# A change to a kernel

A Trainium2 kernel in raw Bass. Each change is traced through the code before it is run; then its result is given, and at the end why.

## The inputs

From the reference program:

~~~python
kernel_name = 'mk_recurrent_d1_jaxref_r4_57a778'
~~~

The reference program's inputs, by name, type and shape:

~~~text
L0_attn_x: float32 [16, 512, 256]
L0_attn_ln0_w: float32 [256]
L0_attn_ln0_b: float32 [256]
L0_attn_ln1_w: float32 [256]
L0_attn_ln1_b: float32 [256]
L0_attn_ln2_w: float32 [256]
L0_attn_ln2_b: float32 [256]
L0_attn_time_decay: float32 [256]
L0_attn_time_first: float32 [256]
L0_attn_tmk: float32 [256]
L0_attn_tmv: float32 [256]
L0_attn_tmr: float32 [256]
L0_attn_Wk: float32 [256, 256]
L0_attn_Wv: float32 [256, 256]
L0_attn_Wr: float32 [256, 256]
L0_attn_Wo: float32 [256, 256]
L0_attn_cmk: float32 [256]
L0_attn_cmr: float32 [256]
L0_attn_Wfk: float32 [1024, 256]
L0_attn_Wfr: float32 [256, 256]
L0_attn_Wfv: float32 [256, 1024]
L0_ffn_Wg: float32 [256, 8]
L0_ffn_W1: float32 [8, 256, 512]
L0_ffn_W2: float32 [8, 512, 256]
~~~

## The kernel

This version passes the check below. Parts that the changes do not touch are left out, as marked.

~~~python
from contextlib import ExitStack
import concourse.bass as bass
from concourse import mybir
F32 = mybir.dt.float32
I32 = mybir.dt.int32
ALU = mybir.AluOpType
ACT = mybir.ActivationFunctionType
# ... lines 8 to 17 stand in the diff
        self.eng, self.sem, self.per_run, self.run, self.waited = eng, sem, per_run, run, waited
        self.k = 0
    def then(self, ins):
        ins.then_inc(self.sem, 1)
        self.k += 1
        return self.k
    def wait(self, k=None):
        self.eng.wait_ge(self.sem, self.run * self.per_run + (self.k if k is None else k))
        if not isinstance(self.run, int):
            self.eng.sem_inc(self.waited)
    def end(self):
        assert self.k == self.per_run, (self.k, self.per_run)
def rwkv_times_moe(nc, x, xT, vec, ln0_w, ln0_b, WkT, WvT, WrT, WoT, WfkT, WfrT, WfvT, Wg, W1, W2,
                   consts, tile_iota, token_ids, pad_rows, sorted_list, xs_rows, out):
    T, C = x.shape
    SEQ = 512
    NB = T // SEQ
    CH = C // P
    J = SEQ // P
    NTILE = T // P
    HID = WfkT.shape[1]
    HC = HID // P
    E, _, F = W1.shape
    FK = F // P
    CAP = max(1, T // E)
# ... lines 43 to 51 stand in the diff
        def sem(name):
            return ctx.enter_context(nc.semaphore(name))
        s_ring = sb("s_ring", [P, 4 * J * C])
        vecs = sb("vecs", [P, CH, len(PARAMS)])
        V = {n: i for i, n in enumerate(PARAMS)}
        wneg = sb("wneg", [P, CH])
        uneg = sb("uneg", [P, CH])
        w0_bc = sb("w0_bc", [P, C])
        b0_bc = sb("b0_bc", [P, C])
        cst = sb("cst", [P, 5, P])
        ident, esum, eprefix, prefix, ones = (cst[:, i, :] for i in range(5))
        stats0 = sb("stats0", [P, NTILE, 2])
        info = sb("info", [P, NTILE, 4])
        place = sb("place", [P, NTILE], I32)
        expert_at = sb("expert_at", [1, NT], I32)
        stats_cur = sb("stats_cur", [P, J, 2])
        place_cur = sb("place_cur", [P, LT], I32)
        info_cur = sb("info_cur", [P, LT, 4], I32)
        bnst = sb("bnst", [P, J, 6])
        mv1 = sb("mv1", [P, J, 2])
        mv2 = sb("mv2", [P, J, 2])
        cf1 = sb("cf1", [P, 2, J])
        cf2 = sb("cf2", [P, 2, J])
        lnw1 = sb("lnw1", [P, 2, J])
        lnw2 = sb("lnw2", [P, 2, J])
        minus_half = sb("minus_half", [P, NTILE])
        ARENA = 33800
        arena = sb("arena", [P, ARENA])
        at = [0]
        def part(n):
            at[0] += n
            assert at[0] <= ARENA
            return arena[:, at[0] - n:at[0]]
        first_dead = at[0]
        mixA = part(3 * CH * SEQ).rearrange("p (m c t) -> p m c t", m=3, c=CH)
        dmix = part(CH * SEQ).rearrange("p (c t) -> p c t", c=CH)
# ... lines 88 to 93 left out
        pp = part(SEQ + 1)
        aa = part(SEQ + 1)
        bb = part(SEQ + 1)
        att = part(CH * SEQ).rearrange("p (c t) -> p c t", c=CH)
        hT = part(CH * (SEQ + 1)).rearrange("p (c t) -> p c t", c=CH)
        moe_end = at[0]
        hn = part(J * C).rearrange("p (j c) -> p j c", j=J)
        x_in = part(J * C).rearrange("p (j c) -> p j c", j=J)
# ... lines 102 to 104 left out
        wk, wv, wr, wo, wfr = (part(CH * C).rearrange("p (k n) -> p k n", k=CH) for _ in range(5))
        wfk = part(CH * HID).rearrange("p (k n) -> p k n", k=CH)
        wfv = part(HC * C).rearrange("p (k n) -> p k n", k=HC)
        DESK = 10240
        desk = sb("desk", [P, DESK])
        xa = [desk[:, i * 1024:(i + 1) * 1024].rearrange("p (j c) -> p j c", j=J) for i in range(2)]
        xta = [desk[:, 2048 + i * 1024:3072 + i * 1024].rearrange("p (k t) -> p k t", k=CH) for i in range(2)]
        ra = 4096
        NE = NTILE * E
# ... lines 114 to 118 left out
        logits, probs, work, pexp, selT, oneT, win, mask8 = (routing() for _ in range(8))
        small = routing(8 * NTILE)
        mvA = routing(2 * NTILE)
        wg_sb = routing(CH * E)
        wgc = routing(CH * E)
        erev = routing(E)
        gate = routing(NTILE)
        reset = routing(NE)
        ids_sb = routing(NTILE).bitcast(I32)
        tiny = routing(64)
# ... lines 129 to 133 left out
        def ring(n, depth):
            rc[0] += n * depth
            assert rc[0] <= moe_end
            return [arena[:, rc[0] - n * (d + 1):rc[0] - n * d] for d in range(depth)]
        rows = ring(2 * C, RING)
        xn_t = ring(C, 2)
        xnT = [a.rearrange("p (k t) -> p k t", k=CH) for a in ring(C, 2)]
        w1_t = [a.rearrange("p (k f) -> p k f", k=CH) for a in ring(CH * F, 2)]
        hT_t = [a.rearrange("p (f t) -> p f t", f=FK) for a in ring(F, 2)]
        th_t = ring(C, 2)
        out_t = ring(C, RING)
        list_sb = sb("list_sb", [P, NT, 4], I32)
        row_idx = [sb(f"row_idx{i}", [P, 1], I32) for i in range(RING)]
        info_t = [sb(f"info_t{i}", [P, 4], I32) for i in range(RING)]
        psT = ctx.enter_context(nc.psum_tensor("psT", [P, 2, 512], F32))
# ... lines 149 to 156 stand in the diff
        h1_ready mix1_step mix1_done proj_done kvr_ready wkv_step pre_done exp_done att_done o_done
        x2_done ln2_step ln2_stats cf2_ready hn2_ready tr2_done h2_ready mix2_step mix2_done
        kf_done relu_done sq_done fr_done sigf_done kv_done s_done s_step rstd1_step rstd2_step
# ... lines 160 to 162 left out
        S = {n: sem(n) for n in names}
        def tile_row(b):
            return s_ring[:, ds((b & 3) * (J * C), J * C)]
        def wait_run(eng, s, value):
            eng.wait_ge(s, value)
            if not isinstance(value, int):
                eng.sem_inc(S["waited"])
        xT_k = xT.rearrange("(k p) t -> p k t", p=P)
        xrows = x.rearrange("(n p) c -> p n c", p=P)
        xs_store = xs_rows.rearrange("(n p) c -> p n c", p=P)
        y_ps = [psM[:, 2, 0:C], psR[:, 0:C]]
        def steps(eng, step):
            for t in range(-3, RING):
                step(t, t % RING, t // RING)
            with eng.Fori(1, NT // RING - 1) as g:
                for i in range(RING):
                    step(RING * g + i, i, g)
            for t in range(NT - RING, NT):
                step(t, t % RING, t // RING)
# ... lines 182 to 210 stand in the diff
                wait_run(sp, S["x0_ready"], b)
                wait_run(sp, S["x_out"], b * 16)
            def store_s(b):
# ... lines 214 to 223 stand in the diff
                wait_run(sp, S["s_out"], (b - 3) * 16)
                load_x(b)
                store_s(b - 3)
            sp.wait_ge(S["routed"], 1)
            for e in range(E):
                sp.dma_start(w2_sb.rearrange("p (e k f) -> p e k f", e=E, k=FK)[:, e],
                             W2[e].rearrange("(k p) f -> p k f", p=P)).then_inc(S["w2_in"], 16)
            store_s(NB - 3)
            sp.wait_ge(S["mix2_done"], 2 * NB)
            for e in range(E):
                sp.dma_start(w1_sb.rearrange("p (e k f) -> p e k f", e=E, k=CH)[:, e],
                             W1[e].rearrange("(k p) f -> p k f", p=P)).then_inc(S["w1_in"], 16)
            store_s(NB - 2)
            sp.wait_ge(S["list_scattered"], 16 * NTILE)
            sp.dma_start(list_sb[:].rearrange("p n w -> p (n w)"),
                         sorted_list.rearrange("(p n) w -> p (n w)", p=P)).then_inc(S["list_in"], 16)
            store_s(NB - 1)
        @block.gpsimd
# ... lines 242 to 276 stand in the diff
                st = Steps(pool, S[step], 2, b, S["waited"])
                wait_run(pool, S[stats], b + 1)
                pool.tensor_scalar(lnw[:, 0], mv[:, :, 1], EPS, 1.0, ALU.add, ALU.mult)
                st.then(pool.tensor_scalar(lnw[:, 1], mv[:, :, 0], -1.0, 0.0, ALU.mult, ALU.add))
                st.wait()
                st.then(pool.tensor_tensor(cf[:, 0], lnw[:, 0], minus_half[:, 0:J], ALU.pow))
                st.wait()
                pool.tensor_tensor(cf[:, 1], lnw[:, 1], cf[:, 0], ALU.mult).then_inc(S[ready], 1)
                st.end()
            def rstd1(b):
                rstd(b, "ln1_stats", mv1, lnw1, cf1, "rstd1_step", "cf1_ready")
            def rstd2(b):
                rstd(b, "ln2_stats", mv2, lnw2, cf2, "rstd2_step", "cf2_ready")
            def round_(b, listing=False, ahead=True):
                if ahead:
                    rstd1(b + 1)
# ... lines 293 to 300 stand in the diff
                round_(b, True)
            round_(NB - 1, True, False)
            add_to_list(NB)
# ... lines 304 to 313 left out
            pool.wait_ge(S["mix2_done"], 2 * NB)
# ... lines 315 to 318 left out
            pool.wait_ge(S["x_out"], 16 * NB)
            pool.wait_ge(S["s_out"], 16 * NB)
            for t in range(RING):
                gather(t, t)
            with pool.Fori(0, NT // RING - 1) as g:
# ... lines 324 to 328 left out
            for i in range(RING):
                pool.wait_ge(S[f"rows_out{i}"], 16 * (NT // RING))
        @block.scalar
# ... lines 332 to 339 stand in the diff
                if not (isinstance(b, int) and b < 2):
                    wait_run(act, S["tr2_done"], b - 1)
                for j in range(J):
                    ins = act.activation(hn[:, j], x_in[:, j], ACT.Identity,
                                         scale=stats_cur[:, j, 0:1], bias=stats_cur[:, j, 1:2])
                ins.then_inc(S["x0_ready"], 1)
            def norm(b, cf, cf_ready, ready):
                wait_run(act, S[cf_ready], b + 1)
                xs = tile_row(b)
                for j in range(J):
                    ins = act.activation(hn[:, j], xs[:, j * C:(j + 1) * C], ACT.Identity,
                                         scale=cf[:, 0, j:j + 1], bias=cf[:, 1, j:j + 1])
                ins.then_inc(S[ready], 1)
            def affine(b, tr_done, w, bias, ready):
                wait_run(act, S[tr_done], b + 1)
                for c in range(CH):
                    act.activation(hT[:, c, 1:SEQ + 1], psT[:, c, :], ACT.Identity,
                                   scale=vecs[:, c, V[w]:V[w] + 1], bias=vecs[:, c, V[bias]:V[bias] + 1]
                                   ).then_inc(S[ready], 1)
# ... lines 359 to 380 left out
            def exps(b, c):
                act.wait_ge(S["pre_done"], b * CH + (c + 1))
                act.activation(E1[c], E1[c], ACT.Exp).then_inc(S["exp_done"], 1)
                act.activation(E2[c], E2[c], ACT.Exp, scale=-1.0).then_inc(S["exp_done"], 1)
# ... lines 385 to 397 left out
                                   ACT.Tanh, scale=0.5).then_inc(S["sigf_done"], 1)
            def relus(b, lo, hi):
                for h in range(lo, hi):
# ... lines 401 to 407 stand in the diff
                if ffn:
                    relus(b - 1, 2, 4)
                exps(b, 1)
# ... lines 411 to 416 stand in the diff
                    sigmoid_fr(b - 1)
                if ahead:
                    norm1(b + 1)
                    affine1(b + 1)
                norm2(b)
                affine2(b)
                if ahead:
                    take_kvr(b + 1)
            norm0(0)
            norm1(0)
# ... lines 427 to 433 stand in the diff
            square(NB - 1, HC - 1)
            sigmoid_fr(NB - 1)
            def xn(t, i, g):
# ... lines 437 to 441 left out
                act.activation(xn_t[i % 2], rows[i][:, 0:C], ACT.Identity, scale=nf[:, 2:3], bias=nf[:, 3:4]
# ... lines 443 to 460 left out
                if not isinstance(t, int) or t >= 0:
                    tanh(t, i)
# ... lines 463 to 498 stand in the diff
                    ins = pe.matmul(psR[:, 1:2], eprefix, tiny[:, 6:7], start=True, stop=True)
                elif point == 1:
                    for j in range(J):
                        ins = pe.transpose(psR[:, j * P:(j + 1) * P], oneT[:, j * P:(j + 1) * P], ident)
                elif point == 2:
                    ins = pe.matmul(psR[:], prefix, pexp, start=True, stop=True)
                else:
                    ins = pe.matmul(psR[:], ones, pexp, start=True, stop=True)
                ins.then_inc(S["route_pe"], 1)
            nothing = lambda b, point: None
            def turn(b, ready, done):
                wait_run(pe, S[ready], b + 1)
# ... lines 511 to 514 left out
            def turn1(b):
                if not (isinstance(b, int) and b < 2):
                    wait_run(pe, S["h2_ready"], CH * b - CH)
                turn(b, "hn1_ready", "tr1_done")
            def turn2(b):
                wait_run(pe, S["h1_ready"], CH * b + 2 * CH) if not (isinstance(b, int) and b == NB - 1) else None
                turn(b, "hn2_ready", "tr2_done")
            def project(b):
                for m, w in enumerate((wk, wv, wr)):
                    pe.wait_ge(S["mix1_done"], 3 * b + (m + 1))
                    for c in range(CH):
                        u = m * CH + c
                        if u >= 3:
                            pe.wait_ge(S["kvr_ready"], b * (3 * CH) + (u - 2))
                        elif not (isinstance(b, int) and b == 0):
                            if u == 0:
                                wait_run(pe, S["kvr_ready"], b * (3 * CH))
                                if not (isinstance(b, int) and b == 1):
                                    wait_run(pe, S["sigf_done"], 2 * b - 2)
                            else:
                                wait_run(pe, S["x2_done"], b)
                        for k in range(CH):
                            ins = pe.matmul(psM[:, u % 3, :], w[:, k, c * P:(c + 1) * P], mixA[:, m, k, :],
                                            start=(k == 0), stop=(k == CH - 1))
                        ins.then_inc(S["proj_done"], 1)
# ... lines 540 to 549 left out
            def hidden(b, extra, rnd):
                wait_run(pe, S["mix2_done"], 2 * b + 1)
                for h in range(HC):
                    if h < 3:
                        if isinstance(b, int) and b == NB - 1:
                            pe.wait_ge(S["x2_done"], NB)
                            pe.wait_ge(S["sigf_done"], 2 * NB - 2)
# ... lines 557 to 584 left out
            def round_(b, extra, ffn=True, ahead=True):
                if ffn:
                    hidden(b - 1, extra, b)
                    receptance(b - 1)
                    extra(b, 1)
                    channel_out(b - 1, 0)
                    channel_out(b - 1, 1)
                else:
                    extra(b, 0)
                    extra(b, 1)
                project_out(b)
                if ahead:
                    turn1(b + 1)
                extra(b, 2)
                if ffn:
                    channel_out(b - 1, 2)
                    channel_out(b - 1, 3)
                turn2(b)
# ... lines 603 to 616 stand in the diff
            receptance(NB - 1)
            for j in range(J):
                channel_out(NB - 1, j)
            def turn_x(t, i):
# ... lines 621 to 623 left out
                for k in range(CH):
                    ins = pe.transpose(psT[:, i % 2, k * P:(k + 1) * P], xn_t[i % 2][:, k * P:(k + 1) * P], ident)
# ... lines 626 to 635 left out
            def mlp_out(t, i):
# ... lines 637 to 641 left out
                for f in range(FK):
                    ins = pe.matmul(y_ps[i % 2], hT_t[i % 2][:, f, :], w2_sb[:, ds(w + f * C, C)],
# ... lines 644 to 651 left out
                    mlp_out(t, i)
            pe.wait_ge(S["w2_in"], 16 * E)
# ... lines 654 to 670 stand in the diff
                wait_run(v, S["a_stats"], b + 1)
                for j in range(J):
                    ins = v.bn_aggr(mv1[:, j], bnst[:, j])
                st.then(ins)
                st.wait()
# ... lines 676 to 736 stand in the diff
                    st.then(v.tensor_tensor(t_f, t_f, kept, ALU.max))
                st.wait()
# ... lines 739 to 752 stand in the diff
                assert R.k == R_COUNTS, R.k
                R.then(v.tensor_tensor_scan(win, ones[:, 0:1].to_broadcast([P, SEQ]), work, 0.0, ALU.mult, ALU.add))
            def select():
                v.wait_ge(S["route_pe"], 1)
                R.then(v.tensor_scalar(tiny[:, 7:8], psR[:, 0:1], -1.0, float(CAP), ALU.mult, ALU.add))
                R.wait()
                R.then(v.tensor_tensor(tiny[:, 8:9], tiny[:, 7:8], psR[:, 1:2], ALU.subtract))
                R.wait()
                R.then(v.scalar_tensor_tensor(win, win, tiny[:, 8:9], work, ALU.is_le, ALU.mult))
                R.wait()
                R.then(v.tensor_tensor(oneT, oneT, win, ALU.add))
                assert R.k == R_SEL, R.k
# ... lines 765 to 795 left out
            def place_tokens():
# ... lines 797 to 832 left out
                R.then(v.scalar_tensor_tensor(place[:], sm(4), float(NT), sm(5), ALU.mult, ALU.add))
                R.then(v.tensor_scalar(info[:, :, 1:2].rearrange("p t o -> p (t o)"), gate, 0.5, None, ALU.mult))
                tw3 = tw[0:1, :].rearrange("p (n e) -> p n e", e=E)
                R.then(v.tensor_tensor(tw3, iota_sb[0:1, :].rearrange("p (n o) -> p n o", o=1).to_broadcast([1, NT, E]),
                                       c8(3)[0:1, :].rearrange("p (o e) -> p o e", o=1).to_broadcast([1, NT, E]), ALU.is_ge))
                R.wait()
                R.then(v.tensor_reduce(win[0:1, 0:NT], tw3, AX_X, ALU.add))
                R.wait()
                R.then(v.tensor_scalar(expert_at[:], win[0:1, 0:NT], float(E - 1), float(CH * F), ALU.min, ALU.mult))
                R.wait()
                v.tensor_copy(tiny[:, 60:61], tiny[:, 0:1]).then_inc(S["routed"], 1)
                R.end()
            nothing = lambda b, point: None
            def list_part(b):
# ... lines 847 to 855 stand in the diff
                    wait_run(v, S["x0_ready"], b)
                v.tensor_copy(stats_cur[:].rearrange("p j s -> p (j s)"),
                              stats0[:].rearrange("p t s -> p (t s)")[:, ds(b * (2 * J), 2 * J)]
                              ).then_inc(S["fetched"], 1)
            def moments(b, mv, st, ready):
                xs = tile_row(b)
                for j in range(J):
                    ins = v.bn_stats(bnst[:, j], xs[:, j * C:(j + 1) * C])
                st.then(ins)
                st.wait()
                for j in range(J):
                    ins = v.bn_aggr(mv[:, j], bnst[:, j])
                ins.then_inc(S[ready], 1)
            def embed(b):
                st = Steps(v, S["embed_step"], 3, b, S["waited"])
# ... lines 871 to 878 left out
            def mix(b, ready, step, outs, done):
                st = Steps(v, S[step], 1, b, S["waited"])
                for c in range(CH):
                    v.wait_ge(S[ready], CH * b + (c + 1))
# ... lines 883 to 936 left out
            def wkv(b, extra):
                st = Steps(v, S["wkv_step"], 14, b, S["waited"])
# ... lines 939 to 946 left out
            def residual1(b):
                st = Steps(v, S["ln2_step"], 1, b, S["waited"])
# ... lines 949 to 954 left out
            def residual2(b):
                st = Steps(v, S["s_step"], 1, b, S["waited"])
# ... lines 957 to 963 left out
                st.end()
            def round_(b, extra, ffn=True, ahead=True, listing=False):
                if ahead:
                    fetch(b + 1)
                wkv(b, extra)
                if ahead:
                    embed(b + 1)
                extra(b, 2)
                residual1(b)
                if ahead:
                    mix1(b + 1)
                extra(b, 3)
                if ffn:
                    residual2(b - 1)
# ... lines 978 to 990 stand in the diff
            round_(NB - 1, nothing, ahead=False, listing=True)
            list_part(NB)
            residual2(NB - 1)
            def take_index(t, i):
                src = list_sb[:, t, 0:1] if isinstance(t, int) else list_sb[:, ds(t, 1), 0:1].rearrange("p n w -> p (n w)")
                v.tensor_copy(row_idx[i][:], src).then_inc(S["idx_ready"], 1)
            def take_info(t, i, g):
                if not (isinstance(t, int) and t < RING):
                    wait_run(v, S[f"rows_out{i}"], g * 16)
                src = list_sb[:, t, :] if isinstance(t, int) else list_sb[:, ds(t, 1), :].rearrange("p n w -> p (n w)")
                v.tensor_copy(info_t[i][:], src).then_inc(S["info_ready"], 1)
            def mlp_input(t, i):
                src = expert_at[0:1, t:t + 1] if isinstance(t, int) else expert_at[0:1, ds(t, 1)]
# ... lines 1004 to 1010 left out
            def combine(t, i, g):
                st = Steps(v, S["combine_step"], 2, t, S["waited"])
# ... lines 1013 to 1019 left out
                v.tensor_tensor(out_t[i], th, rows[i][:, 0:C], ALU.add).then_inc(S["combined"], 1)
# ... lines 1021 to 1037 left out
def kernel(**inputs):
# ... lines 1039 to 1043 left out
    T, C = x.shape
    E = a["L0_ffn_Wg"].shape[1]
    names = dict(ln1_w="ln1_w", ln1_b="ln1_b", ln2_w="ln2_w", ln2_b="ln2_b", decay="time_decay",
                 first="time_first", tmk="tmk", tmv="tmv", tmr="tmr", cmk="cmk", cmr="cmr")
    p = np.arange(P)
    same = p[:, None] % E == p[None, :] % E
    consts = np.concatenate([
# ... lines 1051 to 1077 left out
~~~

## The check

Each version is built for the chip and then run in the instruction-level simulator with its race detector on. The run must end, and the outputs must be finite and agree with the reference within bounds. A version can fail by a data race, a semaphore race, a deadlock, NaN or inf, wrong values, a read of memory that it has not written, or a refusal by the build. The simulator fills memory that was never written with NaN and refuses most reads of bytes that still belong to an earlier tile.

## Change 1, to the kernel above

~~~diff
--- before.py
+++ after.py
@@ -8,10 +8,12 @@
 AX_X = mybir.AxisListType.X
 ds = bass.ds
 P = 128
-BIT_ROUNDS = 8
-LIST_ROUND = BIT_ROUNDS + 1
+ROUTER_ROUNDS = 3
+BIT_ROUND = 4
+SELECT_ROUND = BIT_ROUND + 7
+LIST_ROUND = SELECT_ROUND + 1
 RING = 6
-R_PEXP, R_COUNTS, R_SEL, R_ONEHOT, R_KEPT, R_ALL = 7, 10, 15, 27, 28, 51
+R_PEXP, R_COUNTS, R_SEL, R_ONEHOT, R_KEPT, R_ALL = 9, 13, 18, 30, 31, 54
 PARAMS = ["ln1_w", "ln1_b", "ln2_w", "ln2_b", "decay", "first", "tmk", "tmv", "tmr", "cmk", "cmr"]
 class Steps:
     def __init__(self, eng, sem, per_run, run, waited):
@@ -43,9 +45,9 @@
     EPS = 1e-5
     NT = sorted_list.shape[0] // P
     NCH = NTILE // J
-    LT = NTILE // (NB - LIST_ROUND + 1)
+    LT = -(-NTILE // (NB - LIST_ROUND + 1))
     assert CH == 2 and J == 4 and E * NCH == P and NT >= NTILE + E - 1 and NT % RING == 0
-    assert LT * (NB - LIST_ROUND + 1) == NTILE and 4 * BIT_ROUNDS >= 30
+    assert NB == 4 * (ROUTER_ROUNDS + 1) and BIT_ROUND == ROUTER_ROUNDS + 1
     with ExitStack() as ctx:
         def sb(name, shape, dt=F32):
             return ctx.enter_context(nc.sbuf_tensor(name, shape, dt))
@@ -149,8 +151,8 @@
         psM = ctx.enter_context(nc.psum_tensor("psM", [P, 3, 512], F32))
         psKV = ctx.enter_context(nc.psum_tensor("psKV", [P, 2, 512], F32))
         psR = ctx.enter_context(nc.psum_tensor("psR", [P, 512], F32))
-        names = """waited params_in consts_in xa_in0 xa_in1 xta_in0 xta_in1 weights_in wg_in halved
-        a_step a_stats logits_done logits_kept wg_mean wg_ready decay_exp pool_const
+        names = """waited params_in consts_in xa_in0 xa_in1 xta_in0 xta_in1 weights_in proj_w_in wg_in halved
+        a_step a_stats logits_done logits_kept wg_mean wg_ready decay_exp pool_const columns_set
         var_ready pow_ready bit_step bit_counted bit_summed route_step route_pe route_exp_in route_exp_out
         probs_turned routed pads_out list_cur list_scattered list_in w1_in w2_in
         x_in x_out s_out fetched x0_ready embed_step ln1_stats cf1_ready hn1_ready tr1_done
@@ -182,29 +184,40 @@
         block = ctx.enter_context(nc.Block())
         @block.sync
         def _(sp):
+            def load_tokens(n):
+                if n >= 2:
+                    sp.wait_ge(S["a_stats"], n - 1)
+                sp.dma_start(xa[n % 2], xrows[:, n * J:(n + 1) * J, :]).then_inc(S[f"xa_in{n % 2}"], 16)
+            def load_channels(n):
+                if n >= 2:
+                    sp.wait_ge(S["logits_done"], n - 1)
+                sp.dma_start(xta[n % 2], xT_k[:, :, n * SEQ:(n + 1) * SEQ]).then_inc(S[f"xta_in{n % 2}"], 16)
+            def load_weights(ready, *pairs):
+                for w_sb, w_dram in pairs:
+                    sp.dma_start(w_sb, w_dram.rearrange("(k p) n -> p k n", p=P)).then_inc(S[ready], 16)
+            load_tokens(0)
+            load_tokens(1)
+            sp.dma_start(x_in, xrows[:, 0:J, :]).then_inc(S["x_in"], 16)
             sp.dma_start(vecs[:], vec.rearrange("(c p) n -> p c n", p=P)).then_inc(S["params_in"], 16)
+            sp.dma_start(w0_bc[:], ln0_w.partition_broadcast(P)).then_inc(S["params_in"], 16)
+            sp.dma_start(b0_bc[:], ln0_b.partition_broadcast(P)).then_inc(S["params_in"], 16)
+            load_tokens(2)
+            load_tokens(3)
+            sp.dma_start(cst[:], consts[:, 0:5 * P].rearrange("p (i q) -> p i q", i=5)).then_inc(S["consts_in"], 16)
+            load_weights("proj_w_in", (wk, WkT), (wv, WvT), (wr, WrT))
             sp.dma_start(wg_sb.rearrange("p (k e) -> p k e", k=CH),
                          Wg.rearrange("(k p) e -> p k e", p=P)).then_inc(S["wg_in"], 16)
-            sp.dma_start(cst[:], consts[:, 0:5 * P].rearrange("p (i q) -> p i q", i=5)).then_inc(S["consts_in"], 16)
+            load_channels(0)
+            load_channels(1)
+            load_weights("weights_in", (wo, WoT), (wfv, WfvT), (wfk, WfkT), (wfr, WfrT))
             sp.dma_start(erev, consts[:, 5 * P:5 * P + E]).then_inc(S["consts_in"], 16)
             sp.dma_start(iota_sb[0:1, :], tile_iota).then_inc(S["consts_in"], 16)
             sp.dma_start(ids_sb, token_ids).then_inc(S["consts_in"], 16)
-            sp.dma_start(w0_bc[:], ln0_w.partition_broadcast(P)).then_inc(S["params_in"], 16)
-            sp.dma_start(b0_bc[:], ln0_b.partition_broadcast(P)).then_inc(S["params_in"], 16)
-            for i in range(2):
-                sp.dma_start(xa[i], xrows[:, i * J:(i + 1) * J, :]).then_inc(S[f"xa_in{i}"], 16)
-                sp.dma_start(xta[i], xT_k[:, :, i * SEQ:(i + 1) * SEQ]).then_inc(S[f"xta_in{i}"], 16)
-            with sp.Fori(1, NB // 2) as g:
-                for i in range(2):
-                    sp.wait_ge(S["a_stats"], 2 * g + (i - 1))
-                    sp.dma_start(xa[i], xrows[:, ds(g * (2 * J) + i * J, J), :]).then_inc(S[f"xa_in{i}"], 16)
-                    sp.wait_ge(S["logits_done"], 2 * g + (i - 1))
-                    sp.dma_start(xta[i], xT_k[:, :, ds(g * (2 * SEQ) + i * SEQ, SEQ)]).then_inc(S[f"xta_in{i}"], 16)
-            for w_sb, w_dram in ((wk, WkT), (wv, WvT), (wr, WrT), (wo, WoT), (wfr, WfrT), (wfk, WfkT), (wfv, WfvT)):
-                sp.dma_start(w_sb, w_dram.rearrange("(k p) n -> p k n", p=P)).then_inc(S["weights_in"], 16)
             sp.dma_start(sorted_list, pad_rows).then_inc(S["pads_out"], 16)
             def load_x(b):
                 sp.dma_start(x_in, xrows[:, ds(b * J, J), :]).then_inc(S["x_in"], 16)
+                store_x(b)
+            def store_x(b):
                 wait_run(sp, S["x_in"], b * 16 + 16)
                 sp.dma_start(xs_store[:, ds(b * J, J), 0:C], x_in).then_inc(S["x_out"], 16)
             def x_free(b):
@@ -214,10 +227,17 @@
                 wait_run(sp, S["s_done"], b + 1)
                 sp.dma_start(xs_store[:, ds(b * J, J), C:2 * C],
                              tile_row(b).rearrange("p (j c) -> p j c", j=J)).then_inc(S["s_out"], 16)
-            load_x(0)
-            for b in (1, 2, 3):
-                x_free(b)
-                load_x(b)
+            store_x(0)
+            for b in range(ROUTER_ROUNDS):
+                x_free(b + 1)
+                load_x(b + 1)
+                for n in range(4 * b + 2, 4 * b + 6):
+                    if b or n >= 4:
+                        load_tokens(n)
+                    load_channels(n)
+            for n in (NB - 2, NB - 1):
+                load_tokens(n)
+                load_channels(n)
             store_s(0)
             with sp.Fori(4, NB) as b:
                 x_free(b)
@@ -242,35 +262,38 @@
         def _(pool):
             pool.memset(minus_half[:], -0.5).then_inc(S["pool_const"], 1)
             pool.wait_ge(S["pool_const"], 1)
-            st = Steps(pool, S["pow_ready"], 8, 0, S["waited"])
             mv = mvA.rearrange("p (n s) -> p n s", s=2)
-            mean, var = mv[:, :, 0], mv[:, :, 1]
             sv = small.rearrange("p (k n) -> p k n", n=NTILE)
-            pool.wait_ge(S["var_ready"], 1)
-            st.then(pool.tensor_scalar(sv[:, 0], var, EPS, 1.0, ALU.add, ALU.mult))
-            st.wait()
-            st.then(pool.tensor_tensor(info[:, :, 2], sv[:, 0], minus_half[:], ALU.pow))
-            st.wait()
-            pool.tensor_tensor(sv[:, 1], var, info[:, :, 2], ALU.mult)
-            st.then(pool.tensor_scalar(sv[:, 2], mean, -1.0, 0.0, ALU.mult, ALU.add))
-            st.wait()
-            st.then(pool.tensor_tensor(sv[:, 3], sv[:, 1], info[:, :, 2], ALU.mult))
-            st.wait()
-            st.then(pool.tensor_scalar(sv[:, 4], sv[:, 3], EPS, 1.0, ALU.add, ALU.mult))
-            st.wait()
-            st.then(pool.tensor_tensor(sv[:, 5], sv[:, 4], minus_half[:], ALU.pow))
-            st.wait()
-            st.then(pool.tensor_tensor(stats0[:, :, 0], sv[:, 5], info[:, :, 2], ALU.mult))
-            st.wait()
-            pool.tensor_tensor(stats0[:, :, 1], sv[:, 2], stats0[:, :, 0], ALU.mult)
-            st.then(pool.tensor_tensor(info[:, :, 3], sv[:, 2], info[:, :, 2], ALU.mult))
-            st.end()
+            def norm_scales(g):
+                st = Steps(pool, S["pow_ready"], 8, g, S["waited"])
+                n = slice(g * 4 * J, (g + 1) * 4 * J)
+                mean, var, half = mv[:, n, 0], mv[:, n, 1], minus_half[:, n]
+                scale0, offset0, r, offset = stats0[:, n, 0], stats0[:, n, 1], info[:, n, 2], info[:, n, 3]
+                pool.wait_ge(S["a_step"], 8 * g + 8)
+                st.then(pool.tensor_scalar(sv[:, 0, n], var, EPS, 1.0, ALU.add, ALU.mult))
+                st.wait()
+                st.then(pool.tensor_tensor(r, sv[:, 0, n], half, ALU.pow))
+                st.wait()
+                pool.tensor_tensor(sv[:, 1, n], var, r, ALU.mult)
+                st.then(pool.tensor_scalar(sv[:, 2, n], mean, -1.0, 0.0, ALU.mult, ALU.add))
+                st.wait()
+                st.then(pool.tensor_tensor(sv[:, 3, n], sv[:, 1, n], r, ALU.mult))
+                st.wait()
+                st.then(pool.tensor_scalar(sv[:, 4, n], sv[:, 3, n], EPS, 1.0, ALU.add, ALU.mult))
+                st.wait()
+                st.then(pool.tensor_tensor(sv[:, 5, n], sv[:, 4, n], half, ALU.pow))
+                st.wait()
+                st.then(pool.tensor_tensor(scale0, sv[:, 5, n], r, ALU.mult))
+                st.wait()
+                pool.tensor_tensor(offset0, sv[:, 2, n], scale0, ALU.mult)
+                st.then(pool.tensor_tensor(offset, sv[:, 2, n], r, ALU.mult))
+                st.end()
             def add_to_list(b):
                 n = b - LIST_ROUND + 1
                 wait_run(pool, S["list_cur"], n)
                 if isinstance(b, int) and b == LIST_ROUND:
                     pool.wait_ge(S["pads_out"], 16)
-                for j in range(LT):
+                for j in range(NTILE - (n - 1) * LT if b is NB else LT):
                     pool.indirect_dma_start(sorted_list[:, :], bass.IndirectOffsetOnAxis(place_cur[:, j:j + 1], axis=0),
                                             info_cur[:, j, :], None).then_inc(S["list_scattered"], 16)
             def rstd(b, stats, mv, lnw, cf, step, ready):
@@ -293,8 +316,12 @@
                 rstd2(b)
                 if listing:
                     add_to_list(b)
+            norm_scales(0)
             rstd1(0)
-            with pool.Fori(0, LIST_ROUND) as b:
+            for b in range(ROUTER_ROUNDS):
+                round_(b)
+                norm_scales(b + 1)
+            with pool.Fori(ROUTER_ROUNDS, LIST_ROUND) as b:
                 round_(b)
             round_(LIST_ROUND, True)
             with pool.Fori(LIST_ROUND + 1, NB - 1) as b:
@@ -332,8 +359,6 @@
         def _(act):
             act.wait_ge(S["params_in"], 48)
             act.activation(wneg[:], vecs[:, :, V["decay"]], ACT.Exp).then_inc(S["decay_exp"], 1)
-            act.wait_ge(S["route_exp_in"], 1)
-            act.activation(probs, logits, ACT.Exp).then_inc(S["route_exp_out"], 1)
             def norm0(b):
                 wait_run(act, S["fetched"], b + 1)
                 wait_run(act, S["x_in"], 16 * b + 16)
@@ -401,7 +426,7 @@
                     relu(b, h)
                     if h:
                         square(b, h - 1)
-            def round_(b, ffn, ahead):
+            def round_(b, ffn, ahead, softmax=False):
                 if ffn:
                     relus(b - 1, 0, 2)
                 exps(b, 0)
@@ -411,6 +436,9 @@
                 if ffn:
                     relus(b - 1, 4, HC)
                     square(b - 1, HC - 1)
+                if softmax:
+                    act.wait_ge(S["route_exp_in"], 1)
+                    act.activation(probs, logits, ACT.Exp).then_inc(S["route_exp_out"], 1)
                 if ahead:
                     norm0(b + 1)
                 if ffn:
@@ -427,7 +455,10 @@
             affine1(0)
             take_kvr(0)
             round_(0, False, True)
-            with act.Fori(1, NB - 1) as b:
+            with act.Fori(1, ROUTER_ROUNDS) as b:
+                round_(b, True, True)
+            round_(ROUTER_ROUNDS, True, True, softmax=True)
+            with act.Fori(BIT_ROUND, NB - 1) as b:
                 round_(b, True, True)
             round_(NB - 1, True, False)
             relus(NB - 1, 0, HC)
@@ -463,36 +494,35 @@
             steps(act, step)
         @block.tensor
         def _(pe):
-            pe.wait_ge(S["consts_in"], 64)
-            pe.wait_ge(S["wg_in"], 16)
-            for k in range(CH):
-                ins = pe.matmul(psR[:, 0:E], ones, wg_sb[:, k * E:(k + 1) * E], start=(k == 0), stop=(k == CH - 1))
-            ins.then_inc(S["wg_mean"], 1)
-            pe.wait_ge(S["wg_ready"], 1)
-            def router(g, first):
-                for i in range(2):
-                    pe.wait_ge(S[f"xta_in{i}"], g * 16 + 16)
-                    if not first:
-                        wait_run(pe, S["logits_kept"], 2 * g + (i - 1))
+            def router_weights():
+                pe.wait_ge(S["wg_in"], 16)
+                for k in range(CH):
+                    ins = pe.matmul(psR[:, 0:E], ones, wg_sb[:, k * E:(k + 1) * E], start=(k == 0), stop=(k == CH - 1))
+                ins.then_inc(S["wg_mean"], 1)
+                pe.wait_ge(S["wg_ready"], 1)
+            def router(n, q, g):
+                pe.wait_ge(S[f"xta_in{q % 2}"], g * 16 + 16)
+                if not (isinstance(n, int) and n < 4):
+                    wait_run(pe, S["logits_kept"], n - 3)
+                for j in range(J):
+                    for k in range(CH):
+                        ins = pe.matmul(psR[:, (q * J + j) * E:(q * J + j + 1) * E], xta[q % 2][:, k, j * P:(j + 1) * P],
+                                        wgc[:, k * E:(k + 1) * E], start=(k == 0), stop=(k == CH - 1))
+                ins.then_inc(S["logits_done"], 1)
+            def router_point(b, point):
+                router(b * 4 + (4 + point), point, b * 2 + (2 + point // 2))
+            def sum_bit(b, point):
+                pe.wait_ge(S["bit_counted"], (b - BIT_ROUND) * 4 + (point + 3))
+                pe.matmul(psR[:, 0:1], esum, tiny[:, 4:5], start=True, stop=True).then_inc(S["bit_summed"], 1)
+            def softmax(b, point):
+                if point == 1:
+                    pe.wait_ge(S["route_step"], R_PEXP)
                     for j in range(J):
-                        for k in range(CH):
-                            ins = pe.matmul(psKV[:, i, j * E:(j + 1) * E], xta[i][:, k, j * P:(j + 1) * P],
-                                            wgc[:, k * E:(k + 1) * E], start=(k == 0), stop=(k == CH - 1))
-                    ins.then_inc(S["logits_done"], 1)
-            router(0, True)
-            with pe.Fori(1, NB // 2) as g:
-                router(g, False)
-            pe.wait_ge(S["route_step"], R_PEXP)
-            for j in range(J):
-                ins = pe.transpose(psT[:, 0, j * P:(j + 1) * P], pexp[:, j * P:(j + 1) * P], ident)
-            ins.then_inc(S["probs_turned"], 1)
-            def sum_bit(b, point):
-                k = b * 4 + point
-                pe.wait_ge(S["bit_counted"], k + 1)
-                pe.matmul(psR[:, 0:1], esum, tiny[:, 4:5], start=True, stop=True).then_inc(S["bit_summed"], 1)
+                        ins = pe.transpose(psR[:, j * P:(j + 1) * P], pexp[:, j * P:(j + 1) * P], ident)
+                    ins.then_inc(S["probs_turned"], 1)
+                elif point >= 2:
+                    sum_bit(b, point)
             def route(b, point):
-                if b != BIT_ROUNDS:
-                    return
                 pe.wait_ge(S["route_step"], (R_COUNTS, R_SEL, R_ONEHOT, R_KEPT)[point])
                 if point == 0:
                     pe.matmul(psR[:, 0:1], esum, tiny[:, 5:6], start=True, stop=True)
@@ -603,14 +633,22 @@
                 if ahead:
                     project(b + 1)
                 extra(b, 3)
+            pe.wait_ge(S["consts_in"], 16)
+            turn1(0)
+            pe.wait_ge(S["proj_w_in"], 48)
+            project(0)
+            router_weights()
+            for n in range(4):
+                router(n, n, n // 2)
             pe.wait_ge(S["halved"], 1)
-            turn1(0)
-            project(0)
-            round_(0, sum_bit, ffn=False)
-            with pe.Fori(1, BIT_ROUNDS) as b:
+            round_(0, router_point, ffn=False)
+            with pe.Fori(1, ROUTER_ROUNDS) as b:
+                round_(b, router_point)
+            round_(ROUTER_ROUNDS, softmax)
+            with pe.Fori(BIT_ROUND, SELECT_ROUND) as b:
                 round_(b, sum_bit)
-            round_(BIT_ROUNDS, route)
-            with pe.Fori(BIT_ROUNDS + 1, NB - 1) as b:
+            round_(SELECT_ROUND, route)
+            with pe.Fori(LIST_ROUND, NB - 1) as b:
                 round_(b, nothing)
             round_(NB - 1, nothing, ahead=False)
             hidden(NB - 1, nothing, NB)
@@ -654,17 +692,29 @@
             steps(pe, step)
         @block.vector
         def _(v):
-            v.wait_ge(S["decay_exp"], 1)
-            v.tensor_scalar(wneg[:], wneg[:], -1.0, None, ALU.mult)
-            v.tensor_scalar(uneg[:], vecs[:, :, V["first"]], -1.0, None, ALU.mult)
-            v.wait_ge(S["wg_mean"], 1)
-            for k in range(CH):
-                ins = v.scalar_tensor_tensor(wgc[:, k * E:(k + 1) * E], psR[:, 0:E], -1.0 / C,
-                                             wg_sb[:, k * E:(k + 1) * E], ALU.mult, ALU.add)
-            ins.then_inc(S["wg_ready"], 1)
+            v.memset(hT[:, :, 0:1], 0.0)
+            v.memset(pp[:, 0:1], -1e38)
+            v.memset(aa[:, 0:1], 0.0)
+            v.memset(bb[:, 0:1], 0.0).then_inc(S["columns_set"], 1)
+            v.wait_ge(S["columns_set"], 1)
+            def prepare():
+                v.wait_ge(S["decay_exp"], 1)
+                v.tensor_scalar(wneg[:], wneg[:], -1.0, None, ALU.mult)
+                v.tensor_scalar(uneg[:], vecs[:, :, V["first"]], -1.0, None, ALU.mult)
+                v.tensor_scalar(wo.rearrange("p k n -> p (k n)"), wo.rearrange("p k n -> p (k n)"), 0.5, None, ALU.mult)
+                v.wait_ge(S["weights_in"], 16 * 4)
+                v.tensor_scalar(wfv.rearrange("p k n -> p (k n)"), wfv.rearrange("p k n -> p (k n)"), 0.5, None,
+                                ALU.mult).then_inc(S["halved"], 1)
+                v.wait_ge(S["halved"], 1)
+            def router_weights():
+                v.wait_ge(S["wg_mean"], 1)
+                for k in range(CH):
+                    ins = v.scalar_tensor_tensor(wgc[:, k * E:(k + 1) * E], psR[:, 0:E], -1.0 / C,
+                                                 wg_sb[:, k * E:(k + 1) * E], ALU.mult, ALU.add)
+                ins.then_inc(S["wg_ready"], 1)
             def statistics(b, i, g):
                 st = Steps(v, S["a_step"], 2, b, S["waited"])
-                v.wait_ge(S[f"xa_in{i}"], g * 16 + 16)
+                wait_run(v, S[f"xa_in{i}"], g * 16 + 16)
                 for j in range(J):
                     ins = v.bn_stats(bnst[:, j], xa[i][:, j])
                 ins.then_inc(S["a_stats"], 1)
@@ -676,61 +726,58 @@
                 st.then(v.tensor_copy(mvA[:, ds(b * (2 * J), 2 * J)], mv1[:].rearrange("p j s -> p (j s)")))
                 st.wait()
                 st.end()
-            def keep_logits(b, i):
-                wait_run(v, S["logits_done"], b + 1)
-                v.tensor_copy(logits[:, ds(b * (J * E), J * E)], psKV[:, i, 0:J * E]).then_inc(S["logits_kept"], 1)
-            with v.Fori(0, NB // 2) as g:
-                for i in range(2):
-                    statistics(2 * g + i, i, g)
-                for i in range(2):
-                    keep_logits(2 * g + i, i)
-            v.tensor_copy(info[:, :, 0:1].rearrange("p t o -> p (t o)").bitcast(I32), ids_sb)
-            v.memset(reset, 1.0).then_inc(S["var_ready"], 1)
-            v.wait_ge(S["weights_in"], 16 * 7)
-            v.tensor_scalar(wo.rearrange("p k n -> p (k n)"), wo.rearrange("p k n -> p (k n)"), 0.5, None, ALU.mult)
-            v.tensor_scalar(wfv.rearrange("p k n -> p (k n)"), wfv.rearrange("p k n -> p (k n)"), 0.5, None,
-                            ALU.mult).then_inc(S["halved"], 1)
+            def keep_logits(n, q):
+                wait_run(v, S["logits_done"], n + 1)
+                v.tensor_copy(logits[:, ds(n * (J * E), J * E)], psR[:, q * J * E:(q + 1) * J * E]
+                              ).then_inc(S["logits_kept"], 1)
+            def router_point(b, point):
+                statistics(b * 4 + (4 + point), point % 2, b * 2 + (2 + point // 2))
+                keep_logits(b * 4 + point, point)
             R = Steps(v, S["route_step"], R_ALL, 0, S["waited"])
             te = lambda a: a.rearrange("p (t e) -> p t e", e=E)
             et = lambda a: a.rearrange("p (e t) -> p e t", e=E)
             over_e = lambda a: a.rearrange("p (t o) -> p t o", o=1).to_broadcast([P, NTILE, E])
             sm = lambda k: small[:, k * NTILE:(k + 1) * NTILE]
-            v.wait_ge(S["logits_kept"], NB)
-            v.wait_ge(S["var_ready"], 1)
-            R.then(v.memset(et(reset)[:, :, 0], 0.0))
-            v.wait_ge(S["pow_ready"], 8)
-            R.then(v.tensor_tensor(te(logits), te(logits), info[:, :, 2:3].to_broadcast([P, NTILE, E]), ALU.mult))
-            R.wait()
-            R.then(v.tensor_reduce(sm(6), te(logits), AX_X, ALU.max))
-            R.wait()
-            v.tensor_tensor(te(logits), te(logits), over_e(sm(6)), ALU.subtract).then_inc(S["route_exp_in"], 1)
-            v.wait_ge(S["route_exp_out"], 1)
-            R.then(v.tensor_reduce(sm(7), te(probs), AX_X, ALU.add))
-            R.wait()
-            R.then(v.reciprocal(sm(6), sm(7)))
-            R.wait()
-            R.then(v.tensor_tensor(te(probs), te(probs), over_e(sm(6)), ALU.mult))
-            R.wait()
-            R.then(v.tensor_copy(pexp.rearrange("p (j t e) -> p j t e", j=J, e=E),
-                                 probs.rearrange("p (t j e) -> p j t e", j=J, e=E)))
-            assert R.k == R_PEXP
-            v.wait_ge(S["probs_turned"], 1)
-            R.then(v.tensor_copy(selT, psT[:, 0, :]))
-            R.wait()
-            v.memset(hT[:, :, 0:1], 0.0)
-            v.memset(pp[:, 0:1], -1e38)
-            v.memset(aa[:, 0:1], 0.0)
-            R.then(v.memset(bb[:, 0:1], 0.0))
-            R.wait()
+            def scores():
+                v.wait_ge(S["logits_done"], NB)
+                R.then(v.tensor_copy(logits[:, (NB - 4) * J * E:NB * J * E], psR[:, 0:4 * J * E]))
+                v.wait_ge(S["logits_kept"], NB - 4)
+                v.wait_ge(S["consts_in"], 64)
+                v.tensor_copy(info[:, :, 0:1].rearrange("p t o -> p (t o)").bitcast(I32), ids_sb)
+                R.then(v.memset(reset, 1.0))
+                R.wait()
+                R.then(v.memset(et(reset)[:, :, 0], 0.0))
+                v.wait_ge(S["pow_ready"], 32)
+                R.then(v.tensor_tensor(te(logits), te(logits), info[:, :, 2:3].to_broadcast([P, NTILE, E]), ALU.mult))
+                R.wait()
+                R.then(v.tensor_reduce(sm(6), te(logits), AX_X, ALU.max))
+                R.wait()
+                v.tensor_tensor(te(logits), te(logits), over_e(sm(6)), ALU.subtract).then_inc(S["route_exp_in"], 1)
+            def probabilities():
+                v.wait_ge(S["route_exp_out"], 1)
+                R.then(v.tensor_reduce(sm(7), te(probs), AX_X, ALU.add))
+                R.wait()
+                R.then(v.reciprocal(sm(6), sm(7)))
+                R.wait()
+                R.then(v.tensor_tensor(te(probs), te(probs), over_e(sm(6)), ALU.mult))
+                R.wait()
+                R.then(v.tensor_copy(pexp.rearrange("p (j t e) -> p j t e", j=J, e=E),
+                                     probs.rearrange("p (t j e) -> p j t e", j=J, e=E)))
+                assert R.k == R_PEXP, R.k
+            def turned_probabilities():
+                v.wait_ge(S["probs_turned"], 1)
+                R.then(v.tensor_copy(selT, psR[:]))
+                R.wait()
             t_f, bit, cand, kept, cnt = (tiny[:, k:k + 1] for k in range(5))
             def try_bit(b, point):
-                st = Steps(v, S["bit_step"], 3 * 4, b, S["waited"])
-                st.k = 3 * point
-                if isinstance(b, int) and b == 0 and point == 0:
+                bits = 2 + point
+                st = Steps(v, S["bit_step"], 3 * 4, b - BIT_ROUND, S["waited"])
+                st.k = 3 * bits
+                if isinstance(b, int) and b == ROUTER_ROUNDS and point == 2:
                     st.then(v.memset(t_f, 0.0))
                     st.then(v.memset(bit.bitcast(I32), 1 << 29))
                 else:
-                    wait_run(v, S["bit_summed"], b * 4 + point)
+                    wait_run(v, S["bit_summed"], (b - BIT_ROUND) * 4 + bits)
                     v.tensor_scalar(bit.bitcast(I32), bit.bitcast(I32), 1, None, ALU.logical_shift_right)
                     st.then(v.scalar_tensor_tensor(kept, psR[:, 0:1], float(CAP), cand, ALU.is_ge, ALU.mult))
                     st.wait()
@@ -739,14 +786,23 @@
                 st.then(v.tensor_tensor(cand.bitcast(I32), t_f.bitcast(I32), bit.bitcast(I32), ALU.bitwise_or))
                 st.wait()
                 v.tensor_scalar(work, selT, cand, None, ALU.is_ge, ALU.add, accum_out=cnt).then_inc(S["bit_counted"], 1)
+            def softmax(b, point):
+                if point < 3:
+                    (scores, probabilities, turned_probabilities)[point]()
+                if point >= 2:
+                    try_bit(b, point)
             def route(b, point):
-                if b == BIT_ROUNDS:
+                if b == SELECT_ROUND:
                     (count_ties, select, choose, keep_prefix)[point]()
-                elif b == BIT_ROUNDS + 1 and point == 0:
+                elif b == LIST_ROUND and point == 0:
                     place_tokens()
             def count_ties():
-                v.wait_ge(S["bit_summed"], 4 * BIT_ROUNDS)
-                v.wait_ge(S["bit_counted"], 4 * BIT_ROUNDS)
+                v.wait_ge(S["bit_summed"], 30)
+                v.wait_ge(S["bit_counted"], 30)
+                R.then(v.scalar_tensor_tensor(kept, psR[:, 0:1], float(CAP), cand, ALU.is_ge, ALU.mult))
+                R.wait()
+                R.then(v.tensor_tensor(t_f, t_f, kept, ALU.max))
+                R.wait()
                 v.tensor_scalar(oneT, selT, t_f, None, ALU.is_gt, ALU.add, accum_out=tiny[:, 5:6])
                 R.then(v.tensor_scalar(work, selT, t_f, None, ALU.is_equal, ALU.add, accum_out=tiny[:, 6:7]))
                 R.wait()
@@ -847,9 +903,10 @@
                 n = b - LIST_ROUND
                 if not (isinstance(b, int) and b == LIST_ROUND):
                     wait_run(v, S["list_scattered"], n * (16 * LT))
-                v.tensor_copy(place_cur[:], place[:, ds(n * LT, LT)])
-                v.tensor_copy(info_cur[:].rearrange("p t w -> p (t w)"),
-                              info[:].rearrange("p t w -> p (t w)")[:, ds(n * (4 * LT), 4 * LT)].bitcast(I32)
+                size = NTILE - n * LT if b is NB else LT
+                v.tensor_copy(place_cur[:, 0:size], place[:, ds(n * LT, size)])
+                v.tensor_copy(info_cur[:].rearrange("p t w -> p (t w)")[:, 0:4 * size],
+                              info[:].rearrange("p t w -> p (t w)")[:, ds(n * (4 * LT), 4 * size)].bitcast(I32)
                               ).then_inc(S["list_cur"], 1)
             def fetch(b):
                 if not (isinstance(b, int) and b == 0):
@@ -978,13 +1035,22 @@
                 mix2(b)
                 if listing:
                     list_part(b)
+            for n in range(4):
+                statistics(n, n % 2, n // 2)
+            v.wait_ge(S["pow_ready"], 8)
             fetch(0)
             embed(0)
             mix1(0)
-            round_(0, try_bit, ffn=False)
-            with v.Fori(1, BIT_ROUNDS) as b:
+            prepare()
+            router_weights()
+            round_(0, router_point, ffn=False)
+            with v.Fori(1, ROUTER_ROUNDS) as b:
+                round_(b, router_point)
+            v.wait_ge(S["pow_ready"], 16)
+            round_(ROUTER_ROUNDS, softmax)
+            with v.Fori(BIT_ROUND, SELECT_ROUND) as b:
                 round_(b, try_bit)
-            round_(BIT_ROUNDS, route)
+            round_(SELECT_ROUND, route)
             round_(LIST_ROUND, route, listing=True)
             with v.Fori(LIST_ROUND + 1, NB - 1) as b:
                 round_(b, nothing, listing=True)
~~~

### Trace

1. Hunks in order.
   - Constants: BIT_ROUNDS becomes ROUTER_ROUNDS=3, BIT_ROUND=4, SELECT_ROUND=11, LIST_ROUND=12; R_* move by 2 or 3.
   - LT becomes a ceiling; NB is asserted to be 16.
   - Semaphores `proj_w_in` and `columns_set` are added.
   - Sync: the loads are reordered; token and channel loads are spread over rounds 0 to 2.
   - Pool: `norm_scales(g)` runs in four groups; the last list part is shorter.
   - Scalar: the softmax Exp moves into round 3.
   - Tensor: router logits go to psR instead of psKV, and the probability transposes to psR instead of psT.
   - Vector: memsets come first, then `prepare`, `router_weights`, `statistics`, `router_point`, `softmax`, and bits at rounds 3 to 10.

2. Shapes. NB=16 and SEQ=512 give T=8192, NTILE=64. J=4, NCH=16, and E*NCH=128 gives E=8. CH=2 gives C=256. LT=ceil(64/(16-12+1))=13. `4*J*E`=128 columns of psR per four groups; group q sits at columns 32q to 32q+31.

3. List parts. Pool adds lists at b=12, 13, 14, 15 and `add_to_list(NB)`: five parts, n=1..5. The last has 64-4*13=12 entries. In `b is NB`, both names hold the same integer object, so the test is true there and false for loop values. Vector's n=4 uses size 64-52=12, offset 52. Its wait is 4*16*13=832, the increments of four full parts. Total 52+12=64, matching `16 * NTILE`. Counts close.

4. Statistics and loads. The preamble covers n=0..3; router point (b,p) takes n=4b+4+p, ending at b=2, p=3: n=15. Sync preamble loads tokens 0..3 and channels 0,1. For b=0, n=2..5: tokens 4,5 and channels 2..5. For b=1, n=6..9 and b=2, n=10..13, then 14 and 15. All 16 are covered. `load_tokens(n)` waits `a_stats` >= n-1, so group n-2 has been read. Two loads on `xa_in` in flight together? Load n+2 waits until statistics n has passed its own wait, so each parity semaphore has one load in flight. Closed by `sp.wait_ge(S["a_stats"], n - 1)`.

5. Does Sync deadlock? At b=0, `x_free(1)` waits `x0_ready` >= 1, needing `norm0(0)`, which needs `fetched` 1 and `x_in` 16. Vector reaches fetch(0) after statistics(0..3) and `pow_ready` 8. Pool's `norm_scales(0)` waits `a_step` >= 8, four statistics times two. Tokens 2 and 3 are issued before any round. Vector's round 0 `router_point(0,0)` needs token 4; Sync issues it after `load_x(1)` and channels 2,3. Channel 2 waits `logits_done` >= 1 and channel 3 waits 2, which Tensor's router(0), router(1) post from channels 0,1. Vector must post `wg_ready` first: in `router_weights` after `prepare`. `prepare` needs the four weight loads, issued before this. No cycle there.

6. Tensor preamble: `turn1(0)`, `project(0)`, router weights, then routers 0..3, which need channels 2,3. Those are behind `x_free(1)`, met by the Scalar preamble. Scalar goes norm0(0), norm1(0), affine1(0), take_kvr(0); its inputs come from turn1(0) and project(0). No dependence on routers. In round 0, Tensor's router_point(0,0) is n=4 with q=0 and waits `logits_kept` >= 1. Vector's point 0 does statistics(4), then keep_logits(0). Channel 4 comes after token 4 (needs `a_stats` 3) and waits `logits_done` 3; it is reachable. Token 5 needs `a_stats` 4. Good. For b=1 the sync loop begins with `x_free(2)`, waiting `x0_ready` 2, which is `norm0(1)` in Scalar round 0; `fetch(1)` comes before wkv. Scalar's norm0(1) sits after exps(0,1); those need Vector's pre-steps in wkv(0), whose extras need tokens 4,5 and logits 0,1. Channels 4,5 are issued before `x_free(2)`. Points 2,3 of round 0 need tokens 6,7, which follow `x_free(2)` and `load_x(2)`; `x_out` for x(1) needs only the DMA. Does norm0(1) wait on anything after point 2? The visible order is exps then norm0; `fetched` 2 is posted at the round's start. Embed(1) comes before extra 2 and needs x0_ready 2, which Scalar can post. Closes.

7. psR rows and banks. Does Tensor write psR while Vector reads it? router(4) writes columns 0..31 after `logits_kept` 1, but Vector may then read group 1 only at point 1, after Tensor has started router(4). Trace: after keep_logits(0) Vector posts 1; Tensor may run router(4) while Vector next executes keep_logits(1), reading columns 32..63 of the same bank. The Trainium skill says one bank and quadrant touched by Tensor write and Vector read at once collides even on disjoint columns. Is there an order? router(4) posts `logits_done` 5; keep_logits(1) waits only `logits_done` >= 2, met in the preamble. Tensor's router(5) waits `logits_kept` 2. So router(4) against keep_logits(1) depends on what stands between in time.

8. Question: do other waits separate them? Vector's statistics(5) lies between and needs token 5, which Sync issues after `load_channels(4)`, whose data router(4) needs; that orders issue of the loads only, not router(4)'s finish. Tensor's round 0 with `ffn=False` runs extra(0,0), extra(0,1) straight after the preamble and `halved`. Vector's keep_logits(1) sits in wkv at point 1; no printed wait there names `logits_done` 5. Are there waits the other way through Sync? Channel 5 waits `logits_done` >= 4 only. Hence no printed line orders them. The same holds for router(5) against keep_logits(2), and for sum_bit only with its own handshake.

9. Does the race report cover it? Byte ranges are disjoint: columns 0..31 against 32..63. A byte-based detector would stay silent; a bank-based one would report it. In the passing code psKV[:,0] and psKV[:,1] were separate banks, and `logits_kept` released each; that pattern kept bank use clean. Here it does not.

10. Flags in the bank: each 32-column block's matmul groups start with `start=(k == 0)`, and each closes before the next, so cleared bits hurt no open sum.

11. Remaining counts. scores adds R.then for copy, reset memset, reset zero, multiply, max: 5; probabilities four more: 9 = R_PEXP. turned: 10. count_ties: 3 more = 13 = R_COUNTS. Select adds 5: 18. Bits: round 3 gives 2, rounds 4..10 give 28, total 30; `bit_summed` 30 matches. With b=3, sum_bit waits (-1)*4+2+3=1. `st.run` is -1 at round 3: wait 12*(-1)+8=-4... with bits=4, k=12, so 12-12+2=2 after two increments. Good. At b=4, point 0: bits 2, k=6, total 6; increments so far 3 (the first) +3 = 6 if the first try posts 3.

12. First try: two memsets and `cand` give 3; second gives 3. Matches. `pow_ready` 32 at scores: `norm_scales(3)` follows Pool round 2 and needs `a_step` 32, met in round 2. `fetch(4)` in round 3 reads group 1 statistics, covered by `pow_ready` 16. `v.wait_ge(S["pow_ready"], 16)` precedes it.

13. `prepare` scales wo before its own `weights_in` wait. The line `v.tensor_scalar(wo..., 0.5...)` comes before `v.wait_ge(S["weights_in"], 16 * 4)`, and before it Vector has only waited `decay_exp`, `mix1` inputs and `columns_set`. The wo load is issued after channels 0,1; none of Vector's earlier waits carries its completion. Vector therefore reads and writes wo while the DMA may be writing it, and may read never-written bytes.

14. Weighing. The unordered wo access stands on every schedule as a race: a DMA write of wo against a Vector read and write, with no wait between. The sync order puts token, param, projection and channel loads ahead of wo, so the data may or may not be there; if not, the read would be of unwritten memory. It is met before the psR bank overlap of step 7. A race report is the likelier first form, since the detector needs only the missing order; an unwritten read or NaN comes next.

Verdict before the run: it fails with a data race (chance of passing: 4 in 100).

### Result

The version failed with a semaphore race.

~~~text
SemaphoreRace: SP (I-73) increments semaphore 102:consts_in from 16 to 32 and is not ordered after PE (I-1699)'s wait for it >= 16, which can be met by SP (I-62) (incremented it to 16) and also by this update: on hardware the wait may pass after either.
~~~

## Trying a fix

PE (I-1699) waits `consts_in` >= 16 for `cst`. SP (I-62) raises it to 16, SP (I-73) to 32; the latter is ordered after neither that wait nor I-62, so part counts may mix. The change set this off by lowering PE's wait from 64, the four-load total. `cst` needs its own semaphore; waiting for 64 again would undo the early start. The remaining three loads then total 48, which `scores` awaits.

Three other ordering faults are mended: `wo` is scaled before `weights_in` (step 13); `psR` is written and read unordered (steps 7 and 8), where `logits_done` n + 4 makes the turns alternate; and point 2's `statistics` overwrites `mv1`, likely just filled by `embed(b + 1)`, while Pool's `rstd1` reads it, hence a separate tile.

~~~diff
--- before.py
+++ after.py
@@ -71,4 +71,5 @@
         info_cur = sb("info_cur", [P, LT, 4], I32)
         bnst = sb("bnst", [P, J, 6])
+        mv0 = sb("mv0", [P, J, 2])
         mv1 = sb("mv1", [P, J, 2])
         mv2 = sb("mv2", [P, J, 2])
@@ -152,5 +153,5 @@
         psKV = ctx.enter_context(nc.psum_tensor("psKV", [P, 2, 512], F32))
         psR = ctx.enter_context(nc.psum_tensor("psR", [P, 512], F32))
-        names = """waited params_in consts_in xa_in0 xa_in1 xta_in0 xta_in1 weights_in proj_w_in wg_in halved
+        names = """waited params_in cst_in consts_in xa_in0 xa_in1 xta_in0 xta_in1 weights_in proj_w_in wg_in halved
         a_step a_stats logits_done logits_kept wg_mean wg_ready decay_exp pool_const columns_set
         var_ready pow_ready bit_step bit_counted bit_summed route_step route_pe route_exp_in route_exp_out
@@ -204,5 +205,5 @@
             load_tokens(2)
             load_tokens(3)
-            sp.dma_start(cst[:], consts[:, 0:5 * P].rearrange("p (i q) -> p i q", i=5)).then_inc(S["consts_in"], 16)
+            sp.dma_start(cst[:], consts[:, 0:5 * P].rearrange("p (i q) -> p i q", i=5)).then_inc(S["cst_in"], 16)
             load_weights("proj_w_in", (wk, WkT), (wv, WvT), (wr, WrT))
             sp.dma_start(wg_sb.rearrange("p (k e) -> p k e", k=CH),
@@ -634,5 +635,5 @@
                     project(b + 1)
                 extra(b, 3)
-            pe.wait_ge(S["consts_in"], 16)
+            pe.wait_ge(S["cst_in"], 16)
             turn1(0)
             pe.wait_ge(S["proj_w_in"], 48)
@@ -702,6 +703,6 @@
                 v.tensor_scalar(wneg[:], wneg[:], -1.0, None, ALU.mult)
                 v.tensor_scalar(uneg[:], vecs[:, :, V["first"]], -1.0, None, ALU.mult)
+                v.wait_ge(S["weights_in"], 16 * 4)
                 v.tensor_scalar(wo.rearrange("p k n -> p (k n)"), wo.rearrange("p k n -> p (k n)"), 0.5, None, ALU.mult)
-                v.wait_ge(S["weights_in"], 16 * 4)
                 v.tensor_scalar(wfv.rearrange("p k n -> p (k n)"), wfv.rearrange("p k n -> p (k n)"), 0.5, None,
                                 ALU.mult).then_inc(S["halved"], 1)
@@ -721,12 +722,12 @@
                 wait_run(v, S["a_stats"], b + 1)
                 for j in range(J):
-                    ins = v.bn_aggr(mv1[:, j], bnst[:, j])
+                    ins = v.bn_aggr(mv0[:, j], bnst[:, j])
                 st.then(ins)
                 st.wait()
-                st.then(v.tensor_copy(mvA[:, ds(b * (2 * J), 2 * J)], mv1[:].rearrange("p j s -> p (j s)")))
+                st.then(v.tensor_copy(mvA[:, ds(b * (2 * J), 2 * J)], mv0[:].rearrange("p j s -> p (j s)")))
                 st.wait()
                 st.end()
             def keep_logits(n, q):
-                wait_run(v, S["logits_done"], n + 1)
+                wait_run(v, S["logits_done"], n + 4)
                 v.tensor_copy(logits[:, ds(n * (J * E), J * E)], psR[:, q * J * E:(q + 1) * J * E]
                               ).then_inc(S["logits_kept"], 1)
@@ -743,5 +744,5 @@
                 R.then(v.tensor_copy(logits[:, (NB - 4) * J * E:NB * J * E], psR[:, 0:4 * J * E]))
                 v.wait_ge(S["logits_kept"], NB - 4)
-                v.wait_ge(S["consts_in"], 64)
+                v.wait_ge(S["consts_in"], 48)
                 v.tensor_copy(info[:, :, 0:1].rearrange("p t o -> p (t o)").bitcast(I32), ids_sb)
                 R.then(v.memset(reset, 1.0))
~~~

`cst_in` has one increment, and both `consts_in` and `weights_in` are awaited at their full totals, so no partial count remains. `mv0` adds eight floats per partition. The wait for n + 4 asks for Tensor's previous point, as `try_bit` does through `bit_summed`, so a cycle is unlikely. The main risks are a left-out wait on `consts_in` at 64 and the place of point 1 in `wkv` against Scalar's moved Exp. Chance of passing: 62 in 100.

The patched version failed with a data race.

~~~text
RaceCondition: Single-core race (core 0)
WRITE(bnst) without proper synchronization with prior op READ(bnst) which is DVE instruction #127, but this WRITE is only synchronized with DVE instructions through #126.
Prior Instruction I-4210 : DVE BNStatsAggregate wait:S[embed_step]>=6 out=[dt.float32@mv1_set:[[8, 128], [1, 2]]] in=[dt.float32@bnst_set:[[24, 128], [1, 6]]] 
Current Instruction I-4215 : DVE BNStats wait:S[xa_in0]>=64 out=[dt.float32@bnst_set:[[24, 128], [1, 6]]] in=[dt.float32@desk_set:[[10240, 128], [1, 256]]] 
~~~

### A second try, on top of the first

The `consts_in` race is gone from the report and another ordering fault that it hid shows. The first patch parted `mv0` from `mv1` but left `bnst` shared, so it fell short. I-4210, DVE instruction #127, is a `bn_aggr` into `mv1` after `embed_step` >= 6, which is `embed(1)` in round 0. I-4215 waits `xa_in0` >= 64: 16 * 3 + 16, so g = 3 and n = 6, the `statistics` of point 2. Its `bn_stats` overwrites `bnst`, synchronized only through #126. `moments` posts `ready` with its last `bn_aggr`, and nothing waits before `extra(b, 2)`.

The change set this off by placing `statistics` between the two. A tile of its own removes the conflict; `statistics` already awaits `a_stats` and `a_step` between its own uses, whereas waiting for `ln1_stats` would tie unrelated work.

~~~diff
--- before.py
+++ after.py
@@ -70,4 +70,5 @@
         place_cur = sb("place_cur", [P, LT], I32)
         info_cur = sb("info_cur", [P, LT, 4], I32)
+        bnst0 = sb("bnst0", [P, J, 6])
         bnst = sb("bnst", [P, J, 6])
         mv0 = sb("mv0", [P, J, 2])
@@ -718,9 +719,9 @@
                 wait_run(v, S[f"xa_in{i}"], g * 16 + 16)
                 for j in range(J):
-                    ins = v.bn_stats(bnst[:, j], xa[i][:, j])
+                    ins = v.bn_stats(bnst0[:, j], xa[i][:, j])
                 ins.then_inc(S["a_stats"], 1)
                 wait_run(v, S["a_stats"], b + 1)
                 for j in range(J):
-                    ins = v.bn_aggr(mv0[:, j], bnst[:, j])
+                    ins = v.bn_aggr(mv0[:, j], bnst0[:, j])
                 st.then(ins)
                 st.wait()
~~~

Only `statistics` now touches `bnst0` and `mv0`, and its final `st.wait()` orders each group before the next. The remaining printed uses of `bnst`, all in `moments`, keep the order they had in the passing version. The new tile takes 24 floats per partition, beside eight for `mv0`. Rounds 1 to 15 may not have been checked yet, so a hidden race or a cycle around the moved Exp remains possible. Chance of passing: 66 in 100.

The patched version passed the check.

The last run confirms that the patched version passes the check; it was not run on a chip. The patch cures the reported faults and keeps the early start. The `wo`, `mv0` and n + 4 hunks had no run alone, so they are not proven. That `embed` ends in `moments` rests on left-out lines; the message's `embed_step` and `mv1` agree with it. A wait on `ln1_stats` before point 2's `statistics` could replace `bnst0` but not `mv0`, because Pool's `rstd1` reads `mv1` only after that count is posted.

## Why change 1 failed

The first message turns on this rule: on a DMA semaphore, an increment that a wait did not count is safe only if it is ordered after the wait or after the increments counted. DMAs of one queue do not give the second order. Before the change the wait asked for the total of all four loads, so no single DMA's share mattered.

On hardware the result could be wrong. The Trainium skill's DMA page says a DMA's engines finish independently, and that two DMAs in flight on one semaphore can satisfy a threshold before the first has landed. `turn1(0)` could then use a partly loaded identity.

The second fault has another rule: the check wants a wait that covers the read, or an explicit drain, between a Vector read and a later Vector write of the same bytes, since program order alone did not satisfy it. Before the change `statistics` ran in a loop ahead of every `embed`.

The trace in hindsight. No step visited `consts_in`. Step 6 names "Tensor preamble: `turn1(0)`" and asks only whether its inputs arrive without a cycle; the old and new thresholds were never compared with the four increments. The `.then_inc(S["consts_in"], 16)` lines in the Sync hunk show the fault before any run. Step 4 did ask this question, but only of the token loads.

Step 13's fault is real in the printed code, and the patched version moves the wait above the scaling of `wo`. The step's list of what Vector "has only waited" is too short: it leaves out `xa_in` and `pow_ready`, though neither covers `wo`. Steps 7 and 8 also hold by the skill's bank rule. In the patched version `keep_logits` waits until the router of group `n + 3` has finished, and the next router needs `logits_kept`. Neither fault was reported in a run.

Step 14 ranked the `wo` race first and the verdict named a data race; the first run reported a semaphore race at the wait that opens Tensor's preamble. The data race that came next was on `bnst`. No step asked which tiles `statistics` shares with `moments` once it runs inside the rounds: at point 2 it rewrote `bnst`, and also `mv1`, which Pool's `rstd1(b + 1)` reads with no printed wait between. Step 11's "-4" was a slip that the same step corrected to 2. Its "Select adds 5" is also wrong: `select` adds four, and the fifth is the scan at the end of `count_ties`; the sum of 18 holds.

To carry over. When a wait on a shared DMA semaphore asks for less than the total, list every DMA that increments it and check that each one the wait does not count is ordered after the wait or after the increments that it counts; otherwise the count does not say which data landed. When work moves into a loop, list the scratch tiles it shares with that loop, those of the same engine included.
